# A change to a kernel

A Trainium2 kernel in Tile for eight cores. Each change is traced through the code before it is run; then its result is given, and at the end why.

## The inputs

From the reference program:

~~~python
kernel_name = 'mk_vit_tower_d1_tok_img768_r4_afa6cb'
~~~

The reference program's inputs, by name, type and shape, before any split over the cores:

~~~text
x: bfloat16 [8, 3, 128, 128]
L0_tok_ln_gamma: bfloat16 [3840]
L0_tok_ln_beta: bfloat16 [3840]
L0_tok_w: bfloat16 [3840, 192]
L0_tok_b: bfloat16 [192]
L0_attn_qkv_w: bfloat16 [576, 192]
L0_attn_qkv_b: bfloat16 [576]
L0_attn_out_w: bfloat16 [192, 192]
L0_attn_out_b: bfloat16 [192]
L0_ffn_router_w: bfloat16 [8, 192]
L0_ffn_w1: bfloat16 [8, 192, 768]
L0_ffn_b1: bfloat16 [8, 768]
L0_ffn_w2: bfloat16 [8, 768, 192]
L0_ffn_b2: bfloat16 [8, 192]
~~~

## The kernel

This version passes the check below.

~~~python
import numpy as np
import ml_dtypes
import concourse.bass as bass
import concourse.tile as tile
from concourse import mybir
ALU = mybir.AluOpType
ACT = mybir.ActivationFunctionType
AX = mybir.AxisListType
BF = mybir.dt.bfloat16
F32 = mybir.dt.float32
U32 = mybir.dt.uint32
ET = mybir.EngineType
def input_shard_spec():
    return {"x": (("core_a", "core_b", "hbm"), None, None, None)}
def _mult_mask():
    m = np.zeros((18, 18), np.float32)
    m[1:17, 1:17] += 1
    m[1:17, 0:16] += 1
    m[1:17, 2:18] += 1
    m[0:16, 1:17] += 1
    m[2:18, 1:17] += 1
    return m
def _consts():
    cols = {}
    parts = []
    pos = 0
    def add(name, arr):
        nonlocal pos
        full = np.zeros((128, arr.shape[1]), np.float32)
        full[: arr.shape[0]] = arr
        cols[name] = (pos, arr.shape[0], arr.shape[1])
        parts.append(full)
        pos += arr.shape[1]
    add("ident", np.eye(128, dtype=np.float32))
    tok = np.arange(64)
    j = tok % 8
    add("vcol", np.stack([j > 0, j < 7], 1).astype(np.float32))
    hd = np.arange(96) // 16
    add("hm", (hd[:, None] == np.arange(6)[None]).astype(np.float32))
    NA = pos
    add("mult", np.tile(_mult_mask().reshape(1, 324), (64, 1)))
    hs = np.arange(120) // 10
    blk = (hs[:, None] == (np.arange(192) // 16)[None]).astype(np.float32)
    add("ones", blk)
    add("vblk", blk * (np.arange(120) % 10 < 8)[:, None])
    neg = -1e30
    msk = np.zeros((64, 12, 10), np.float32)
    msk[:, :, 0:8] = np.where((np.arange(8) * 8)[None] <= tok[:, None], 0.0, neg)[:, None, :]
    msk[:, :, 8] = np.where((tok == 0) | ((tok - 1) % 8 == 0), neg, 0.0)[:, None]
    msk[:, :, 9] = np.where(tok % 8 == 0, neg, 0.0)[:, None]
    add("msk", msk.reshape(64, 120))
    add("fold", 0.5 * np.tile(np.eye(64, dtype=np.float32), (2, 1)))
    add("iota", np.tile(np.arange(8, dtype=np.float32)[None], (128, 1)))
    return np.concatenate(parts, 1).astype(ml_dtypes.bfloat16), cols, NA
def kernel(tc, ins, outs):
    nc = tc.nc
    x = ins["x"]
    out = outs[0]
    carr, cols, NA = _consts()
    NC = carr.shape[1]
    cdram = nc.inline_tensor(carr)
    with tc.sbuf_pool(name="big", bufs=1) as big, tc.sbuf_pool(name="sm", bufs=1) as sm, tc.psum_pool(name="ps", bufs=7) as pp:
        def psum(shape, dt=F32):
            return pp.tile(shape, dt, tag="ps", name="ps")
        T = big.tile([64, 3, 18 * 128], BF, name="T")
        wz = big.tile([128, 512], BF, name="wz")
        cst = big.tile([128, NC], BF, name="cst")
        def C(name):
            p, r, w = cols[name]
            return cst[0:r, p : p + w]
        xh = x.tensor if hasattr(x, "tensor") else x
        def xsrc(c, i, ni, j, nj, q0, q1):
            off = c * 16384 + i * 2048 + j * 16 + q0 - 129
            return bass.AP(xh, off, [[2048, ni], [16, nj], [1, q1 - q0]])
        def xsrc3(i, j, nj, q0, q1):
            off = i * 2048 + j * 16 + q0 - 129
            return bass.AP(xh, off, [[16, nj], [16384, 3], [1, q1 - q0]])
        END = 17 * 128 + 18
        G = sm.tile([128, 2, 15], BF, name="G")
        Bt = sm.tile([128, 2, 15], BF, name="Bt")
        W = big.tile([128, 30, 192], BF, name="W")
        wq = sm.tile([96, 6, 192], BF, name="wq")
        wo = sm.tile([96, 2, 192], BF, name="wo")
        rw = sm.tile([8, 192], BF, name="rw")
        WT = sm.tile([97, 2, 768], BF, name="WT")
        brow = sm.tile([67, 192], BF, name="brow")
        b2t = sm.tile([8, 192], BF, name="b2t")
        w1t = big.tile([97, 8, 2, 768], BF, name="w1t")
        w2t = big.tile([128, 8, 3, 384], BF, name="w2t")
        n1T = sm.tile([97, 2, 65], BF, name="n1T")
        oT = sm.tile([97, 2, 64], BF, name="oT")
        n2T = sm.tile([97, 2, 64], BF, name="n2T")
        n8 = sm.tile([97, 2, 12, 10], BF, name="n8")
        eps = sm.tile([64, 1], F32, name="eps")
        ident = C("ident")
        i64 = cst[0:64, 0:64]
        pwarm = pp.tile([128, 512], F32, tag="pw", name="pwarm", bufs=1)
        def warm(n, cols_=512):
            for _ in range(n):
                nc.tensor.matmul(pwarm[:, 0:cols_], lhsT=wz[:, 0:128], rhs=wz[:, 0:cols_], start=True, stop=True)
        with tc.manual_schedule():
            nc.vector.memset(T[32:64, :, 17 * 128 : 17 * 128 + 18], 0.0)
            nc.vector.memset(T[32:64, :, 16 * 128 + 17 : 16 * 128 + 18], 0.0)
            nc.vector.memset(T[0:8, :, 0:18], 0.0)
            nc.vector.memset(T[0:8, :, 128:129], 0.0)
            nc.vector.memset(wz[:], 0.0)
            for c in range(3):
                nc.sync.dma_start(out=T[8:56, c, 0:END], in_=xsrc(c, 1, 6, 0, 8, 0, END))
            nc.scalar.dma_start(out=T[56:63, :, 0 : 16 * 128 + 18], in_=xsrc3(7, 0, 7, 0, 16 * 128 + 18))
            nc.scalar.dma_start(out=T[1:8, :, 128:END], in_=xsrc3(0, 1, 7, 128, END))
            nc.scalar.preload_act_table_set("natural_log_exp_and_others")
            nc.gpsimd.dma_start(out=T[63:64, :, 0 : 16 * 128 + 17], in_=xsrc3(7, 7, 1, 0, 16 * 128 + 17))
            nc.gpsimd.dma_start(out=T[0:1, :, 129:END], in_=xsrc3(0, 0, 1, 129, END))
            nc.gpsimd.dma_start(out=cst[:, 0:NA], in_=cdram[:, 0:NA])
            wsrc = ins["L0_tok_w"].rearrange("(a b c k) e -> b a c (k e)", a=8, b=2, c=16)
            kt = []
            for pl in range(2):
                for k0 in (0, 6, 12):
                    k1 = min(k0 + 6, 15)
                    kt += list(range(pl * 15 + k0, pl * 15 + k1))
                    nc.sync.dma_start(out=W[:, pl * 15 + k0 : pl * 15 + k1, :], in_=wsrc[pl][:, :, k0 * 192 : k1 * 192])
            for dst, nm in ((G, "L0_tok_ln_gamma"), (Bt, "L0_tok_ln_beta")):
                src = ins[nm].rearrange("(a b c k) -> b a c k", a=8, b=2, c=16)
                for pl in range(2):
                    nc.gpsimd.dma_start(out=dst[:, pl, :], in_=src[pl])
            nc.gpsimd.dma_start(out=cst[:, NA:NC], in_=cdram[:, NA:NC])
            nc.gpsimd.memset(brow[64:67, :], 0.0)
            nc.gpsimd.dma_start(out=brow[66:67, :], in_=ins["L0_tok_b"].rearrange("(o e) -> o e", o=1))
            nc.sync.dma_start(out=wq[:], in_=ins["L0_attn_qkv_w"].rearrange("(p t) e -> p t e", t=6))
            nc.sync.dma_start(out=wo[:], in_=ins["L0_attn_out_w"].rearrange("(p t) e -> p t e", t=2))
            for e in range(8):
                nc.sync.dma_start(out=w1t[0:96, e], in_=ins["L0_ffn_w1"][e].rearrange("(t c) f -> c t f", t=2))
                nc.sync.dma_start(out=w2t[:, e], in_=ins["L0_ffn_w2"][e].rearrange("(a p b) c -> p a (b c)", a=3, b=2))
            warm(10)
            Tv = T[:].rearrange("p c (r w) -> p c r w", w=128)
            D = big.tile([64, 3, 3, 2, 144], BF, name="D")
            A = big.tile([64, 3, 324], F32, name="A")
            Av = A[:].rearrange("p c (r w) -> p c r w", w=18)
            junk = big.tile([64, 3, 324], F32, name="junk")
            jv = junk[:].rearrange("p c (r w) -> p c r w", w=18)
            multb = C("mult").rearrange("p (r w) -> p r w", w=18)
            s1 = sm.tile([64, 3], F32, name="s1")
            s2 = sm.tile([64, 3], F32, name="s2")
            X = big.tile([128, 30, 67], BF, name="X")
            SH = [(1, 1), (1, 0), (1, 2), (0, 1), (2, 1)]
            Xc = X[:].rearrange("p (g c) m -> p c g m", c=3)
            Gc = G[:].rearrange("p a (s c) -> p c (a s)", c=3)
            for c in range(3):
                for v in (1, 0, 2):
                    if v == 0:
                        ec = Tv[:, c, 1:17, 0:18:17]
                        nc.vector.tensor_tensor(out=ec, in0=ec, in1=C("vcol").unsqueeze(1).to_broadcast([64, 16, 2]), op=ALU.mult)
                    o = D[:, c, v].rearrange("p a (r w) -> p a r w", w=16)
                    i = Tv[:, c].rearrange("p (r a) w -> p a r w", a=2)[:, :, :, v : v + 16]
                    if v == 2:
                        nc.scalar.copy(o, i)
                    else:
                        nc.vector.tensor_copy(o, i)
            def st1(c):
                nc.vector.scalar_tensor_tensor(out=Av[:, c], in0=Tv[:, c, :, 0:18], scalar=1.0 / 3840, in1=multb, op0=ALU.mult, op1=ALU.mult, accum_out=s1[:, c : c + 1])
            def st2(c):
                nc.vector.scalar_tensor_tensor(out=jv[:, c], in0=Tv[:, c, :, 0:18], scalar=1.0, in1=Av[:, c], op0=ALU.mult, op1=ALU.mult, accum_out=s2[:, c : c + 1])
            def setup_small():
                nc.gpsimd.memset(eps[:], 1e-5)
                nc.gpsimd.memset(n8[:], 0.0)
                nc.gpsimd.memset(n1T[:, :, 0:1], 0.0)
                nc.gpsimd.memset(n1T[96:97, :, :], 1.0)
                nc.gpsimd.memset(oT[96:97, :, :], 1.0)
                nc.gpsimd.memset(n2T[96:97, :, :], 1.0)
                nc.gpsimd.tensor_copy(X[:, :, 64:66], G[:].rearrange("p a k -> p (a k)").unsqueeze(2).to_broadcast([128, 30, 2]))
                nc.gpsimd.tensor_copy(X[:, :, 66:67], Bt[:].rearrange("p a k -> p (a k)").unsqueeze(2))
                nc.gpsimd.dma_start(out=rw[:], in_=ins["L0_ffn_router_w"][:, :])
                nc.gpsimd.dma_start(out=WT[96:97, 1, 0:576], in_=ins["L0_attn_qkv_b"].rearrange("(o t) -> o t", o=1))
                nc.gpsimd.dma_start(out=WT[96:97, 1, 576:768], in_=ins["L0_attn_out_b"].rearrange("(o t) -> o t", o=1))
                nc.gpsimd.dma_start(out=w1t[96:97, :, 1, :], in_=ins["L0_ffn_b1"].rearrange("(o e) f -> o e f", o=1))
                nc.gpsimd.dma_start(out=b2t[:], in_=ins["L0_ffn_b2"][:, :])
            setup_small()
            for c in range(3):
                px = psum([128, 10, 64], BF)
                for g in range(10):
                    pl, s = g // 5, g % 5
                    r0, w0 = SH[s]
                    r = r0 + pl
                    nc.tensor.transpose(px[:, g, :], D[:, c, w0, r % 2, (r // 2) * 16 : (r // 2) * 16 + 128], i64)
                nc.vector.tensor_tensor(
                    out=Xc[:, c, :, 0:64],
                    in0=px[:],
                    in1=Gc[:, c].unsqueeze(2).to_broadcast([128, 10, 64]),
                    op=ALU.mult,
                )
            for c in range(3):
                st1(c)
            mean = sm.tile([64, 1], F32, name="mean")
            nc.vector.tensor_reduce(out=mean[:], in_=s1[:], axis=AX.X, op=ALU.add)
            st2(0)
            st = sm.tile([64, 3], BF, name="st")
            nc.vector.tensor_scalar(out=st[:, 0:1], in0=mean[:], scalar1=-1.0, scalar2=None, op0=ALU.mult)
            msq = sm.tile([64, 1], F32, name="msq")
            nc.vector.tensor_mul(msq[:], mean[:], mean[:])
            st2(1)
            nc.vector.scalar_tensor_tensor(out=st[:, 1:2], in0=mean[:], scalar=-1.0, in1=st[:, 0:1], op0=ALU.mult, op1=ALU.subtract)
            st2(2)
            ex2 = sm.tile([64, 1], F32, name="ex2")
            nc.vector.tensor_reduce(out=ex2[:], in_=s2[:], axis=AX.X, op=ALU.add)
            var = sm.tile([64, 1], F32, name="var")
            nc.vector.tensor_scalar(out=var[:], in0=ex2[:], scalar1=msq[:], scalar2=0.0, op0=ALU.subtract, op1=ALU.max)
            lnv = sm.tile([64, 1], F32, name="lnv")
            nc.scalar.activation(lnv[:], var[:], ACT.Ln, bias=eps[:])
            nc.scalar.activation(st[:, 2:3], lnv[:], ACT.Exp, scale=0.5)
            r2 = sm.tile([64, 1], F32, name="r2")
            nc.scalar.activation(r2[:], lnv[:], ACT.Exp, scale=-1.0)
            lnr = sm.tile([64, 1], F32, name="lnr")
            nc.scalar.mul(lnr[:], lnv[:], -0.5)
            r1 = sm.tile([64, 1], F32, name="r1")
            nc.scalar.activation(r1[:], lnv[:], ACT.Exp, scale=-0.5)
            acc = psum([67, 192])
            psd = psum([67, 64], BF)
            srow = sm.tile([67, 64], BF, name="srow")
            for n, k in enumerate(kt):
                nc.tensor.matmul(acc[:], lhsT=X[:, k, :], rhs=W[:, k, :], start=(n == 0), stop=(n == 29))
            nc.tensor.transpose(psd[64:67, :], st[:], i64)
            nc.scalar.copy(srow[64:67, :], psd[64:67, :])
            brow2 = sm.tile([67, 192], BF, name="brow2")
            nc.vector.tensor_add(brow2[64:67, :], acc[64:67, :], brow[64:67, :])
            nc.tensor.matmul(acc[0:64, :], lhsT=srow[64:67, :], rhs=brow2[64:67, :], start=False, stop=True, skip_group_check=True)
            def layernorm(src, name, scale=1.0, bias=0.0):
                bs = sm.tile([64, 6], F32, name=name + "bs")
                nc.vector.bn_stats(out=bs[:], in_=src)
                mv = sm.tile([64, 2], F32, name=name + "mv")
                nc.vector.bn_aggr(out=mv[:], in_=bs[:])
                lv = sm.tile([64, 1], F32, name=name + "lv")
                rs = sm.tile([64, 1], F32, name=name + "rs")
                nc.scalar.activation(lv[:], mv[:, 1:2], ACT.Ln, bias=eps[:], scale=scale)
                nc.scalar.activation(rs[:], lv[:], ACT.Exp, scale=-0.5, bias=bias)
                u = sm.tile([64, 192], BF, name=name + "u")
                nc.vector.tensor_scalar(out=u[:], in0=src, scalar1=mv[:, 0:1], scalar2=None, op0=ALU.subtract)
                return u, rs
            def normT(u, rs, name):
                dg = sm.tile([64, 64], BF, name=name + "dg")
                nc.vector.tensor_scalar(out=dg[:], in0=i64, scalar1=rs[:], scalar2=None, op0=ALU.mult)
                p = psum([96, 2, 64])
                for t in range(2):
                    nc.tensor.matmul(p[:, t, :], lhsT=u[:, t * 96 : t * 96 + 96], rhs=dg[:], start=True, stop=True)
                return p
            u1, rs1 = layernorm(acc[0:64, :], "ln1", scale=r2[:], bias=lnr[:])
            pws = []
            for t in range(2):
                pw = psum([96, 6, 96], BF)
                for k in range(6):
                    nc.tensor.transpose(pw[:, k, :], wq[:, k, t * 96 : t * 96 + 96], ident[0:96, 0:96])
                pws.append(pw)
            wtv = WT[0:96].rearrange("c t (p k) -> c t k p", k=6)
            p1 = normT(u1, rs1, "ln1")
            nc.scalar.copy(WT[0:96, 0, 0:576].rearrange("c (p k) -> c k p", k=6), pws[0][:])
            nc.vector.tensor_copy(n1T[0:96, :, 1:65], p1[:])
            nc.vector.tensor_copy(WT[0:96, 1, 0:576].rearrange("c (p k) -> c k p", k=6), pws[1][:])
            for t in range(2):
                nc.gpsimd.tensor_copy(n8[:, t, :, 0:8], n1T[:, t, 1:65:8].unsqueeze(1).to_broadcast([97, 12, 8]))
            def mm(o, lhs, rhs, start=True):
                for t in range(2):
                    kk = 96 + t
                    nc.tensor.matmul(o, lhsT=lhs(t, kk), rhs=rhs(t, kk), start=start and t == 0, stop=t == 1)
            def wt(a, b):
                return lambda t, kk: WT[0:kk, t, a:b]
            def ncol(a, b, st=1):
                return lambda t, kk: n1T[0:kk, t, a:b:st]
            sc = psum([64, 12, 10])
            scf = sc[:].rearrange("p h s -> p (h s)")
            nc.tensor.matmul(scf, lhsT=i64, rhs=C("msk"), start=True, stop=False, skip_group_check=True)
            pk = psum([96, 2, 65])
            pq = psum([96, 2, 64])
            for g in range(2):
                mm(pk[:, g, :], wt(192 + g * 96, 288 + g * 96), ncol(0, 65))
            for g in range(2):
                mm(pq[:, g, :], wt(g * 96, g * 96 + 96), ncol(1, 65))
            kb = sm.tile([96, 2, 6, 8], BF, name="kb")
            nc.vector.tensor_tensor(
                out=kb[:],
                in0=pk[:, :, 1:65:8].unsqueeze(2).to_broadcast([96, 2, 6, 8]),
                in1=C("hm").unsqueeze(1).unsqueeze(3).to_broadcast([96, 2, 6, 8]),
                op=ALU.mult,
            )
            qT = sm.tile([96, 2, 64], BF, name="qT")
            nc.scalar.mul(qT[:], pq[:], 0.25)
            prodT = sm.tile([96, 2, 2, 64], BF, name="prodT")
            for t in range(2):
                nc.vector.tensor_tensor(out=prodT[:, :, t, :], in0=pk[:, :, t : t + 64], in1=qT[:], op=ALU.mult)
            pvv = psum([64, 2, 192])
            mm(pvv[:, 0, :], ncol(0, 64), wt(384, 576))
            mm(pvv[:, 1, :], ncol(1, 65), wt(384, 576))
            for g in range(2):
                nc.tensor.matmul(
                    sc[:, 6 * g : 6 * g + 6, 0:8], lhsT=qT[:, g, :], rhs=kb[:, g].rearrange("p h s -> p (h s)"),
                    start=False, stop=False, skip_group_check=True,
                )
            for t in range(2):
                for g in range(2):
                    nc.tensor.matmul(
                        sc[:, 6 * g : 6 * g + 6, 8 + t], lhsT=prodT[:, g, t, :], rhs=C("hm"),
                        start=False, stop=True, skip_group_check=True,
                    )
            hh = sm.tile([64, 2, 192], BF, name="hh")
            nc.scalar.activation(hh[:, 0, :], acc[0:64, :], ACT.Copy, scale=r1[:])
            pv8 = psum([120, 192])
            mm(pv8[:], lambda t, kk: n8[0:kk, t].rearrange("p a b -> p (a b)"), wt(384, 576))
            warm(1)
            mx = sm.tile([64, 12], F32, name="mx")
            nc.vector.tensor_reduce(out=mx[:], in_=sc[:], axis=AX.X, op=ALU.max)
            sd = sm.tile([64, 12, 10], F32, name="sd")
            nc.vector.tensor_tensor(out=sd[:], in0=sc[:], in1=mx[:].unsqueeze(2).to_broadcast([64, 12, 10]), op=ALU.subtract)
            ex = sm.tile([64, 12, 10], BF, name="ex")
            nc.scalar.activation(ex[:], sd[:], ACT.Exp)
            vb = sm.tile([120, 192], BF, name="vb")
            nc.vector.tensor_tensor(out=vb[:], in0=pv8[:], in1=C("vblk"), op=ALU.mult)
            pwo = psum([96, 2, 2, 96], BF)
            for t in range(2):
                for k in range(2):
                    nc.tensor.transpose(pwo[:, t, k, :], wo[:, k, t * 96 : t * 96 + 96], ident[0:96, 0:96])
            pr = psum([96, 2, 8], BF)
            for t in range(2):
                nc.tensor.transpose(pr[:, t, :], rw[:, t * 96 : t * 96 + 96], ident[0:8, 0:8])
            pa = psum([120, 64], BF)
            nc.tensor.transpose(pa[:], ex[:].rearrange("p h s -> p (h s)"), i64)
            eT = sm.tile([120, 64], BF, name="eT")
            nc.scalar.copy(eT[:], pa[:])
            tt = sm.tile([64, 2, 12, 16], BF, name="tt")
            nc.vector.tensor_tensor(
                out=tt[:],
                in0=pvv[:].rearrange("p t (h d) -> p t h d", d=16),
                in1=ex[:, :, 8:10].rearrange("p h t -> p t h").unsqueeze(3).to_broadcast([64, 2, 12, 16]),
                op=ALU.mult,
            )
            ttf = tt[:].rearrange("p t h d -> p t (h d)")
            po = psum([96, 2, 64])
            pden = psum([96, 2, 64])
            sl = [slice(96 * g, 96 * g + 96) for g in range(2)]
            for g in range(2):
                nc.tensor.matmul(pden[:, g, :], lhsT=C("ones")[:, sl[g]], rhs=eT[:], start=True, stop=True)
            rden = sm.tile([96, 2, 64], F32, name="rden")
            nc.vector.reciprocal(rden[:], pden[:])
            for t in range(2):
                nc.scalar.copy(WT[0:96, t, 576:768].rearrange("c (p k) -> c k p", k=2), pwo[:, t])
            for g in range(2):
                nc.tensor.matmul(po[:, g, :], lhsT=vb[:, sl[g]], rhs=eT[:], start=True, stop=False)
                nc.tensor.matmul(po[:, g, :], lhsT=ttf[:, 0, sl[g]], rhs=i64, start=False, stop=False)
                nc.tensor.matmul(po[:, g, :], lhsT=ttf[:, 1, sl[g]], rhs=i64, start=False, stop=True)
            nc.vector.tensor_tensor(out=oT[0:96], in0=po[:], in1=rden[:], op=ALU.mult)
            nc.vector.scalar_tensor_tensor(out=hh[:, 1, :], in0=acc[0:64, :], scalar=r1[:], in1=hh[:, 0, :], op0=ALU.mult, op1=ALU.subtract)
            pout = psum([64, 192])
            nc.tensor.matmul(pout[:], lhsT=i64, rhs=hh[:, 0, :], start=True, stop=False)
            nc.tensor.matmul(pout[:], lhsT=oT[0:96, 0, :], rhs=WT[0:96, 0, 576:768], start=False, stop=False)
            nc.tensor.matmul(pout[:], lhsT=oT[0:97, 1, :], rhs=WT[0:97, 1, 576:768], start=False, stop=False)
            nc.tensor.matmul(pout[:], lhsT=i64, rhs=hh[:, 1, :], start=False, stop=True)
            rT = sm.tile([96, 2, 8], BF, name="rT")
            nc.scalar.copy(rT[:], pr[:])
            u2, rs2 = layernorm(pout[:], "ln2")
            nc.scalar.preload_act_table_set("gelu_and_others")
            warm(3)
            p2 = normT(u2, rs2, "ln2")
            nc.vector.tensor_copy(n2T[0:96], p2[:])
            h2 = sm.tile([64, 192], F32, name="h2")
            nc.scalar.copy(h2[:], pout[:])
            hTs = {}
            def phase_a(e):
                ph = psum([128, 6, 64])
                for k in range(6):
                    a, b = k // 2, k % 2
                    cs = slice(a * 256 + b, a * 256 + b + 255, 2)
                    for t in range(2):
                        kk = 96 + t
                        nc.tensor.matmul(ph[:, k, :], lhsT=w1t[0:kk, e, t, cs], rhs=n2T[0:kk, t, :], start=t == 0, stop=t == 1)
                hT = big.tile([128, 6, 64], BF, name="hT", tag="hT", bufs=6)
                nc.scalar.activation(hT[:], ph[:], ACT.Gelu)
                hTs[e] = hT
            accs = [None]
            def phase_b(pr_):
                py = psum([128, 192])
                for k in range(6):
                    a, b = k // 2, k % 2
                    for z in range(2):
                        nc.tensor.matmul(
                            py[64 * z : 64 * z + 64, :],
                            lhsT=hTs[2 * pr_ + z][:, k, :],
                            rhs=w2t[:, 2 * pr_ + z, a, b * 192 : b * 192 + 192],
                            start=(k == 0),
                            stop=(k == 5),
                        )
                na = sm.tile([128, 192], BF if pr_ == 3 else F32, name="acc%d" % pr_)
                if accs[0] is None:
                    nc.vector.tensor_scalar(out=na[:], in0=py[:], scalar1=gp[:, pr_ : pr_ + 1], scalar2=None, op0=ALU.mult)
                else:
                    nc.vector.scalar_tensor_tensor(out=na[:], in0=py[:], scalar=gp[:, pr_ : pr_ + 1], in1=accs[0][:], op0=ALU.mult, op1=ALU.add)
                accs[0] = na
            phase_a(0)
            lg = psum([128, 8])
            for hf in range(2):
                for t in range(2):
                    nc.tensor.matmul(lg[hf * 64 : hf * 64 + 64, :], lhsT=n2T[0:96, t, :], rhs=rT[:, t, :], start=t == 0, stop=t == 1)
            phase_a(1)
            lgs = sm.tile([128, 8], F32, name="lgs")
            nc.vector.tensor_copy(lgs[:], lg[:])
            m8 = sm.tile([128, 8], F32, name="m8")
            nc.vector.max(out=m8[:], in_=lgs[:])
            dl = sm.tile([128, 1], F32, name="dl")
            nc.vector.tensor_tensor(out=dl[:], in0=m8[:, 1:2], in1=m8[:, 0:1], op=ALU.subtract)
            th = sm.tile([128, 1], F32, name="th")
            nc.scalar.activation(th[:], dl[:], ACT.Tanh, scale=0.5)
            ix = sm.tile([128, 8], U32, name="ix")
            nc.vector.max_index(out=ix[:], in_max=m8[:], in_values=lgs[:])
            ixf = sm.tile([128, 2], F32, name="ixf")
            nc.vector.tensor_copy(ixf[:], ix[:, 0:2])
            mk0 = sm.tile([128, 8], F32, name="mk0")
            nc.vector.tensor_scalar(out=mk0[:], in0=C("iota"), scalar1=ixf[:, 0:1], scalar2=None, op0=ALU.is_equal)
            ms = sm.tile([128, 8], F32, name="ms")
            nc.vector.scalar_tensor_tensor(out=ms[:], in0=C("iota"), scalar=ixf[:, 1:2], in1=mk0[:], op0=ALU.is_equal, op1=ALU.add)
            md = sm.tile([128, 8], F32, name="md")
            nc.vector.scalar_tensor_tensor(out=md[:], in0=C("iota"), scalar=ixf[:, 1:2], in1=mk0[:], op0=ALU.is_equal, op1=ALU.subtract)
            gp = sm.tile([128, 4], F32, name="gp")
            for hf in range(2):
                s_ = slice(hf * 64, hf * 64 + 64)
                nc.vector.scalar_tensor_tensor(out=gp[s_, :], in0=md[s_, hf::2], scalar=th[s_, :], in1=ms[s_, hf::2], op0=ALU.mult, op1=ALU.add)
            gb = sm.tile([64, 8], BF, name="gb")
            nc.vector.scalar_tensor_tensor(out=gb[:], in0=md[0:64, :], scalar=th[0:64, :], in1=ms[0:64, :], op0=ALU.mult, op1=ALU.add)
            phase_a(2)
            phase_a(3)
            phase_b(0)
            pg = psum([8, 64], BF)
            nc.tensor.transpose(pg[:], gb[:], i64)
            gT = sm.tile([8, 64], BF, name="gT")
            nc.vector.tensor_scalar(out=gT[:], in0=pg[:], scalar1=0.5, scalar2=None, op0=ALU.mult)
            phase_a(4)
            phase_a(5)
            phase_b(1)
            phase_a(6)
            phase_a(7)
            phase_b(2)
            fin = psum([64, 192])
            nc.tensor.matmul(fin[:], lhsT=gT[:], rhs=b2t[:], start=True, stop=False)
            phase_b(3)
            nc.tensor.matmul(fin[:], lhsT=C("fold"), rhs=accs[0][:], start=False, stop=True)
            mine = sm.tile([64, 192], BF, name="mine")
            nc.vector.tensor_add(mine[:], h2[:], fin[:])
        every = sm.tile([64, 8, 192], BF, name="every")
        with tc.collective(replica_groups=[list(range(8))], shared_outs=[every[:]], sems=1) as cc:
            (recv,) = cc.sems
            cc.remote_dma_broadcast_einops(every[:], mine[:], remote_sem=recv, repeat="R p f -> S p R f")
            cc.wait_inc(recv, 16, acquire=[every[:]])
        nc.sync.dma_start(out=out.rearrange("r t e -> t r e"), in_=every[:])
~~~

## The check

Each version is built for the chip and then run in the instruction-level simulator with its race detector on. The run must end, and the outputs must be finite and agree with the reference within bounds. A version can fail by a data race, a semaphore race, a deadlock, NaN or inf, wrong values, a read of memory that it has not written, or a refusal by the build. The simulator fills memory that was never written with NaN and refuses most reads of bytes that still belong to an earlier tile. Tile gives a tile its slot at its first write; tiles of one tag take their slots in the order in which the code first writes them, while other ready work may be reordered; a deadlock over slots is found when the kernel is built. The race detector takes semaphore waits and drains, with what follows from them, as order. Queue order serves between TensorE's matmuls and transposes, except in the row-tile case below; on another engine it does not order a compute instruction's write after an earlier compute instruction's read, whatever the distance. It also counts as data races, when nothing orders them, two engines on one PSUM bank and 32-partition quadrant, reads included; two matmuls from different row tiles of one tiling mode into one bank and quadrant; and two Pool instructions in which different Q7 cores both read or both write the same 16 partitions, the cores being counted from each operand's start partition. A wait on an engine's compute instruction covers its earlier compute instructions. Most reads of SBUF or PSUM bytes last written under another tensor's name are refused, padding included.

## Change 1, to the kernel above

~~~diff
--- before.py
+++ after.py
@@ -12,14 +12,6 @@
 ET = mybir.EngineType
 def input_shard_spec():
     return {"x": (("core_a", "core_b", "hbm"), None, None, None)}
-def _mult_mask():
-    m = np.zeros((18, 18), np.float32)
-    m[1:17, 1:17] += 1
-    m[1:17, 0:16] += 1
-    m[1:17, 2:18] += 1
-    m[0:16, 1:17] += 1
-    m[2:18, 1:17] += 1
-    return m
 def _consts():
     cols = {}
     parts = []
@@ -37,8 +29,8 @@
     add("vcol", np.stack([j > 0, j < 7], 1).astype(np.float32))
     hd = np.arange(96) // 16
     add("hm", (hd[:, None] == np.arange(6)[None]).astype(np.float32))
+    add("sgn", np.tile(np.array([[1, -1, -1, 1, 1]], np.float32), (64, 1)))
     NA = pos
-    add("mult", np.tile(_mult_mask().reshape(1, 324), (64, 1)))
     hs = np.arange(120) // 10
     blk = (hs[:, None] == (np.arange(192) // 16)[None]).astype(np.float32)
     add("ones", blk)
@@ -104,25 +96,29 @@
             nc.vector.memset(T[0:8, :, 0:18], 0.0)
             nc.vector.memset(T[0:8, :, 128:129], 0.0)
             nc.vector.memset(wz[:], 0.0)
+            mult = sm.tile([64, 18, 18], BF, name="mult")
+            nc.vector.memset(mult[:], 0.0)
+            nc.vector.memset(mult[:, 0:18:17, 1:17], 1.0)
+            nc.vector.memset(mult[:, 1:17, 0:18:17], 1.0)
+            nc.vector.memset(mult[:, 1:17, 1:17], 3.0)
+            nc.vector.memset(mult[:, 1:17, 2:16], 4.0)
+            nc.vector.memset(mult[:, 2:16, 1:17], 4.0)
+            nc.vector.memset(mult[:, 2:16, 2:16], 5.0)
             for c in range(3):
                 nc.sync.dma_start(out=T[8:56, c, 0:END], in_=xsrc(c, 1, 6, 0, 8, 0, END))
             nc.scalar.dma_start(out=T[56:63, :, 0 : 16 * 128 + 18], in_=xsrc3(7, 0, 7, 0, 16 * 128 + 18))
             nc.scalar.dma_start(out=T[1:8, :, 128:END], in_=xsrc3(0, 1, 7, 128, END))
+            for dst, nm in ((G, "L0_tok_ln_gamma"), (Bt, "L0_tok_ln_beta")):
+                nc.scalar.dma_start(out=dst[:], in_=ins[nm].rearrange("(a b c k) -> a c b k", a=8, b=2, c=16))
             nc.scalar.preload_act_table_set("natural_log_exp_and_others")
             nc.gpsimd.dma_start(out=T[63:64, :, 0 : 16 * 128 + 17], in_=xsrc3(7, 7, 1, 0, 16 * 128 + 17))
             nc.gpsimd.dma_start(out=T[0:1, :, 129:END], in_=xsrc3(0, 0, 1, 129, END))
             nc.gpsimd.dma_start(out=cst[:, 0:NA], in_=cdram[:, 0:NA])
             wsrc = ins["L0_tok_w"].rearrange("(a b c k) e -> b a c (k e)", a=8, b=2, c=16)
-            kt = []
             for pl in range(2):
                 for k0 in (0, 6, 12):
                     k1 = min(k0 + 6, 15)
-                    kt += list(range(pl * 15 + k0, pl * 15 + k1))
                     nc.sync.dma_start(out=W[:, pl * 15 + k0 : pl * 15 + k1, :], in_=wsrc[pl][:, :, k0 * 192 : k1 * 192])
-            for dst, nm in ((G, "L0_tok_ln_gamma"), (Bt, "L0_tok_ln_beta")):
-                src = ins[nm].rearrange("(a b c k) -> b a c k", a=8, b=2, c=16)
-                for pl in range(2):
-                    nc.gpsimd.dma_start(out=dst[:, pl, :], in_=src[pl])
             nc.gpsimd.dma_start(out=cst[:, NA:NC], in_=cdram[:, NA:NC])
             nc.gpsimd.memset(brow[64:67, :], 0.0)
             nc.gpsimd.dma_start(out=brow[66:67, :], in_=ins["L0_tok_b"].rearrange("(o e) -> o e", o=1))
@@ -134,13 +130,10 @@
             warm(10)
             Tv = T[:].rearrange("p c (r w) -> p c r w", w=128)
             D = big.tile([64, 3, 3, 2, 144], BF, name="D")
-            A = big.tile([64, 3, 324], F32, name="A")
-            Av = A[:].rearrange("p c (r w) -> p c r w", w=18)
-            junk = big.tile([64, 3, 324], F32, name="junk")
-            jv = junk[:].rearrange("p c (r w) -> p c r w", w=18)
-            multb = C("mult").rearrange("p (r w) -> p r w", w=18)
-            s1 = sm.tile([64, 3], F32, name="s1")
-            s2 = sm.tile([64, 3], F32, name="s2")
+            jp = big.tile([64, 3, 18, 18], BF, name="jp")
+            ja = big.tile([64, 3, 16, 16], BF, name="ja")
+            mean = sm.tile([64, 1], F32, name="mean")
+            s2p = sm.tile([64, 5], F32, name="s2p")
             X = big.tile([128, 30, 67], BF, name="X")
             SH = [(1, 1), (1, 0), (1, 2), (0, 1), (2, 1)]
             Xc = X[:].rearrange("p (g c) m -> p c g m", c=3)
@@ -156,10 +149,15 @@
                         nc.scalar.copy(o, i)
                     else:
                         nc.vector.tensor_copy(o, i)
-            def st1(c):
-                nc.vector.scalar_tensor_tensor(out=Av[:, c], in0=Tv[:, c, :, 0:18], scalar=1.0 / 3840, in1=multb, op0=ALU.mult, op1=ALU.mult, accum_out=s1[:, c : c + 1])
-            def st2(c):
-                nc.vector.scalar_tensor_tensor(out=jv[:, c], in0=Tv[:, c, :, 0:18], scalar=1.0, in1=Av[:, c], op0=ALU.mult, op1=ALU.mult, accum_out=s2[:, c : c + 1])
+            wins = (
+                (Tv[:, :, 1:17, 1:17], 5.0),
+                (Tv[:, :, 1:17:15, 1:17], 1.0),
+                (Tv[:, :, 1:17, 1:17:15], 1.0),
+                (Tv[:, :, 0:18:17, 1:17], 1.0),
+                (Tv[:, :, 1:17, 0:18:17], 1.0),
+            )
+            for n, (wv, wgt) in enumerate(wins):
+                nc.scalar.activation(ja[:, :, 0 : wv.shape[2], 0 : wv.shape[3]], wv, ACT.Square, scale=float(np.sqrt(wgt / 3840)), accum_out=s2p[:, n : n + 1])
             def setup_small():
                 nc.gpsimd.memset(eps[:], 1e-5)
                 nc.gpsimd.memset(n8[:], 0.0)
@@ -182,26 +180,25 @@
                     r0, w0 = SH[s]
                     r = r0 + pl
                     nc.tensor.transpose(px[:, g, :], D[:, c, w0, r % 2, (r // 2) * 16 : (r // 2) * 16 + 128], i64)
+                warm(1)
                 nc.vector.tensor_tensor(
                     out=Xc[:, c, :, 0:64],
                     in0=px[:],
                     in1=Gc[:, c].unsqueeze(2).to_broadcast([128, 10, 64]),
                     op=ALU.mult,
                 )
-            for c in range(3):
-                st1(c)
-            mean = sm.tile([64, 1], F32, name="mean")
-            nc.vector.tensor_reduce(out=mean[:], in_=s1[:], axis=AX.X, op=ALU.add)
-            st2(0)
+            nc.vector.scalar_tensor_tensor(
+                out=jp[:], in0=Tv[:, :, :, 0:18], scalar=1.0 / 3840, in1=mult[:].unsqueeze(1).to_broadcast([64, 3, 18, 18]),
+                op0=ALU.mult, op1=ALU.mult, accum_out=mean[:],
+            )
             st = sm.tile([64, 3], BF, name="st")
             nc.vector.tensor_scalar(out=st[:, 0:1], in0=mean[:], scalar1=-1.0, scalar2=None, op0=ALU.mult)
             msq = sm.tile([64, 1], F32, name="msq")
             nc.vector.tensor_mul(msq[:], mean[:], mean[:])
-            st2(1)
+            ex2 = sm.tile([64, 1], F32, name="ex2")
+            s2j = sm.tile([64, 5], F32, name="s2j")
+            nc.vector.scalar_tensor_tensor(out=s2j[:], in0=s2p[:], scalar=1.0, in1=C("sgn"), op0=ALU.mult, op1=ALU.mult, accum_out=ex2[:])
             nc.vector.scalar_tensor_tensor(out=st[:, 1:2], in0=mean[:], scalar=-1.0, in1=st[:, 0:1], op0=ALU.mult, op1=ALU.subtract)
-            st2(2)
-            ex2 = sm.tile([64, 1], F32, name="ex2")
-            nc.vector.tensor_reduce(out=ex2[:], in_=s2[:], axis=AX.X, op=ALU.add)
             var = sm.tile([64, 1], F32, name="var")
             nc.vector.tensor_scalar(out=var[:], in0=ex2[:], scalar1=msq[:], scalar2=0.0, op0=ALU.subtract, op1=ALU.max)
             lnv = sm.tile([64, 1], F32, name="lnv")
@@ -216,7 +213,7 @@
             acc = psum([67, 192])
             psd = psum([67, 64], BF)
             srow = sm.tile([67, 64], BF, name="srow")
-            for n, k in enumerate(kt):
+            for n, k in enumerate([s * 3 + c for c in range(3) for s in range(5)] + list(range(15, 30))):
                 nc.tensor.matmul(acc[:], lhsT=X[:, k, :], rhs=W[:, k, :], start=(n == 0), stop=(n == 29))
             nc.tensor.transpose(psd[64:67, :], st[:], i64)
             nc.scalar.copy(srow[64:67, :], psd[64:67, :])
@@ -242,18 +239,25 @@
                 for t in range(2):
                     nc.tensor.matmul(p[:, t, :], lhsT=u[:, t * 96 : t * 96 + 96], rhs=dg[:], start=True, stop=True)
                 return p
-            u1, rs1 = layernorm(acc[0:64, :], "ln1", scale=r2[:], bias=lnr[:])
             pws = []
             for t in range(2):
                 pw = psum([96, 6, 96], BF)
                 for k in range(6):
                     nc.tensor.transpose(pw[:, k, :], wq[:, k, t * 96 : t * 96 + 96], ident[0:96, 0:96])
                 pws.append(pw)
-            wtv = WT[0:96].rearrange("c t (p k) -> c t k p", k=6)
+            pwo = psum([96, 2, 2, 96], BF)
+            for t in range(2):
+                for k in range(2):
+                    nc.tensor.transpose(pwo[:, t, k, :], wo[:, k, t * 96 : t * 96 + 96], ident[0:96, 0:96])
+            pr = psum([96, 2, 8], BF)
+            for t in range(2):
+                nc.tensor.transpose(pr[:, t, :], rw[:, t * 96 : t * 96 + 96], ident[0:8, 0:8])
+            nc.scalar.copy(WT[0:96, 0, 0:576].rearrange("c (p k) -> c k p", k=6), pws[0][:])
+            u1, rs1 = layernorm(acc[0:64, :], "ln1", scale=r2[:], bias=lnr[:])
+            warm(1)
             p1 = normT(u1, rs1, "ln1")
-            nc.scalar.copy(WT[0:96, 0, 0:576].rearrange("c (p k) -> c k p", k=6), pws[0][:])
+            nc.scalar.copy(WT[0:96, 1, 0:576].rearrange("c (p k) -> c k p", k=6), pws[1][:])
             nc.vector.tensor_copy(n1T[0:96, :, 1:65], p1[:])
-            nc.vector.tensor_copy(WT[0:96, 1, 0:576].rearrange("c (p k) -> c k p", k=6), pws[1][:])
             for t in range(2):
                 nc.gpsimd.tensor_copy(n8[:, t, :, 0:8], n1T[:, t, 1:65:8].unsqueeze(1).to_broadcast([97, 12, 8]))
             def mm(o, lhs, rhs, start=True):
@@ -303,7 +307,7 @@
             nc.scalar.activation(hh[:, 0, :], acc[0:64, :], ACT.Copy, scale=r1[:])
             pv8 = psum([120, 192])
             mm(pv8[:], lambda t, kk: n8[0:kk, t].rearrange("p a b -> p (a b)"), wt(384, 576))
-            warm(1)
+            warm(3)
             mx = sm.tile([64, 12], F32, name="mx")
             nc.vector.tensor_reduce(out=mx[:], in_=sc[:], axis=AX.X, op=ALU.max)
             sd = sm.tile([64, 12, 10], F32, name="sd")
@@ -312,13 +316,6 @@
             nc.scalar.activation(ex[:], sd[:], ACT.Exp)
             vb = sm.tile([120, 192], BF, name="vb")
             nc.vector.tensor_tensor(out=vb[:], in0=pv8[:], in1=C("vblk"), op=ALU.mult)
-            pwo = psum([96, 2, 2, 96], BF)
-            for t in range(2):
-                for k in range(2):
-                    nc.tensor.transpose(pwo[:, t, k, :], wo[:, k, t * 96 : t * 96 + 96], ident[0:96, 0:96])
-            pr = psum([96, 2, 8], BF)
-            for t in range(2):
-                nc.tensor.transpose(pr[:, t, :], rw[:, t * 96 : t * 96 + 96], ident[0:8, 0:8])
             pa = psum([120, 64], BF)
             nc.tensor.transpose(pa[:], ex[:].rearrange("p h s -> p (h s)"), i64)
             eT = sm.tile([120, 64], BF, name="eT")
@@ -336,30 +333,31 @@
             sl = [slice(96 * g, 96 * g + 96) for g in range(2)]
             for g in range(2):
                 nc.tensor.matmul(pden[:, g, :], lhsT=C("ones")[:, sl[g]], rhs=eT[:], start=True, stop=True)
-            rden = sm.tile([96, 2, 64], F32, name="rden")
-            nc.vector.reciprocal(rden[:], pden[:])
+            nc.vector.scalar_tensor_tensor(out=hh[:, 1, :], in0=acc[0:64, :], scalar=r1[:], in1=hh[:, 0, :], op0=ALU.mult, op1=ALU.subtract)
             for t in range(2):
                 nc.scalar.copy(WT[0:96, t, 576:768].rearrange("c (p k) -> c k p", k=2), pwo[:, t])
             for g in range(2):
                 nc.tensor.matmul(po[:, g, :], lhsT=vb[:, sl[g]], rhs=eT[:], start=True, stop=False)
                 nc.tensor.matmul(po[:, g, :], lhsT=ttf[:, 0, sl[g]], rhs=i64, start=False, stop=False)
                 nc.tensor.matmul(po[:, g, :], lhsT=ttf[:, 1, sl[g]], rhs=i64, start=False, stop=True)
-            nc.vector.tensor_tensor(out=oT[0:96], in0=po[:], in1=rden[:], op=ALU.mult)
-            nc.vector.scalar_tensor_tensor(out=hh[:, 1, :], in0=acc[0:64, :], scalar=r1[:], in1=hh[:, 0, :], op0=ALU.mult, op1=ALU.subtract)
+            warm(1, 256)
+            nc.vector.tensor_tensor(out=oT[0:96], in0=po[:], in1=pden[:], op=ALU.divide)
             pout = psum([64, 192])
             nc.tensor.matmul(pout[:], lhsT=i64, rhs=hh[:, 0, :], start=True, stop=False)
+            nc.tensor.matmul(pout[:], lhsT=i64, rhs=hh[:, 1, :], start=False, stop=False)
             nc.tensor.matmul(pout[:], lhsT=oT[0:96, 0, :], rhs=WT[0:96, 0, 576:768], start=False, stop=False)
-            nc.tensor.matmul(pout[:], lhsT=oT[0:97, 1, :], rhs=WT[0:97, 1, 576:768], start=False, stop=False)
-            nc.tensor.matmul(pout[:], lhsT=i64, rhs=hh[:, 1, :], start=False, stop=True)
+            nc.tensor.matmul(pout[:], lhsT=oT[0:97, 1, :], rhs=WT[0:97, 1, 576:768], start=False, stop=True)
             rT = sm.tile([96, 2, 8], BF, name="rT")
             nc.scalar.copy(rT[:], pr[:])
             u2, rs2 = layernorm(pout[:], "ln2")
             nc.scalar.preload_act_table_set("gelu_and_others")
-            warm(3)
+            warm(5)
             p2 = normT(u2, rs2, "ln2")
             nc.vector.tensor_copy(n2T[0:96], p2[:])
-            h2 = sm.tile([64, 192], F32, name="h2")
-            nc.scalar.copy(h2[:], pout[:])
+            warm(1)
+            h2 = sm.tile([64, 2, 192], BF, name="h2")
+            nc.scalar.copy(h2[:, 0, :], pout[:])
+            fin = psum([32, 2, 192])
             hTs = {}
             def phase_a(e):
                 ph = psum([128, 6, 64])
@@ -419,6 +417,7 @@
             for hf in range(2):
                 s_ = slice(hf * 64, hf * 64 + 64)
                 nc.vector.scalar_tensor_tensor(out=gp[s_, :], in0=md[s_, hf::2], scalar=th[s_, :], in1=ms[s_, hf::2], op0=ALU.mult, op1=ALU.add)
+            nc.vector.tensor_tensor(out=h2[:, 1, :], in0=pout[:], in1=h2[:, 0, :], op=ALU.subtract)
             gb = sm.tile([64, 8], BF, name="gb")
             nc.vector.scalar_tensor_tensor(out=gb[:], in0=md[0:64, :], scalar=th[0:64, :], in1=ms[0:64, :], op0=ALU.mult, op1=ALU.add)
             phase_a(2)
@@ -434,15 +433,20 @@
             phase_a(6)
             phase_a(7)
             phase_b(2)
-            fin = psum([64, 192])
-            nc.tensor.matmul(fin[:], lhsT=gT[:], rhs=b2t[:], start=True, stop=False)
+            for par in range(2):
+                nc.tensor.matmul(fin[:, par, :], lhsT=gT[:, par::2], rhs=b2t[:], start=par == 0, stop=False, skip_group_check=True)
+                for z in range(2):
+                    nc.tensor.matmul(fin[:, par, :], lhsT=cst[0:64, par:64:2], rhs=h2[:, z, :], start=False, stop=False, skip_group_check=True)
             phase_b(3)
-            nc.tensor.matmul(fin[:], lhsT=C("fold"), rhs=accs[0][:], start=False, stop=True)
-            mine = sm.tile([64, 192], BF, name="mine")
-            nc.vector.tensor_add(mine[:], h2[:], fin[:])
-        every = sm.tile([64, 8, 192], BF, name="every")
-        with tc.collective(replica_groups=[list(range(8))], shared_outs=[every[:]], sems=1) as cc:
-            (recv,) = cc.sems
-            cc.remote_dma_broadcast_einops(every[:], mine[:], remote_sem=recv, repeat="R p f -> S p R f")
-            cc.wait_inc(recv, 16, acquire=[every[:]])
-        nc.sync.dma_start(out=out.rearrange("r t e -> t r e"), in_=every[:])
+            fold = C("fold")
+            for par in range(2):
+                nc.tensor.matmul(fin[:, par, :], lhsT=fold[:, par::2], rhs=accs[0][:], start=False, stop=True, skip_group_check=True)
+            mine = sm.tile([32, 2, 192], BF, name="mine")
+            nc.vector.tensor_copy(mine[:, 0, :], fin[:, 0, :])
+            nc.scalar.copy(mine[:, 1, :], fin[:, 1, :])
+            every = sm.tile([32, 8, 384], BF, name="every")
+            with tc.collective(replica_groups=[list(range(8))], shared_outs=[every[:]], sems=1) as cc:
+                (recv,) = cc.sems
+                cc.remote_dma_broadcast_einops(every[:], mine[:].rearrange("p a e -> p (a e)"), remote_sem=recv, repeat="R p f -> S p R f")
+                cc.wait_inc(recv, 16, acquire=[every[:]])
+            nc.sync.dma_start(out=out.rearrange("r (p t) e -> p r (t e)", t=2), in_=every[:])
~~~

### Trace

1. The hunks, in order.
   - `_mult_mask` and the `mult` constant go; `sgn` [64,5] joins the first constant block.
   - An SBUF tile `mult` [64,18,18] is built by eight VectorE memsets.
   - G and Bt arrive by one ScalarE-queue DMA each; `kt` goes.
   - `A`, `junk`, `s1`, `s2` give way to `jp`, `ja`, `mean`, `s2p`; five ScalarE `Square` activations with `accum_out` replace `st2`, and one VectorE instruction replaces `st1`.
   - The order of the 30 patch matmuls changes.
   - `pwo` and `pr` (tag `ps`) are first written earlier; copies move; the number of `warm` matmuls changes.
   - `rden` goes; `oT` becomes a divide of `po` by `pden`.
   - The `pout` matmuls are reordered; `h2` becomes a bf16 pair [64,2,192].
   - `fin` becomes [32,2,192], and `mine`/`every` become 32 partitions; the collective moves inside the manual schedule.

2. Does `mult` equal the removed mask? The removed mask gives (1,1): centre, left, up = 3; (1,8): centre, left, right, up = 4; (8,8): 5; (0,8): 1; (0,0): 0. The memsets end with rows 0 and 17 at 1, columns 0 and 17 at 1, inner corners 3, inner edges 4, and `mult[:, 2:16, 2:16]` at 5. Equal everywhere, and the first memset covers all bytes before the instruction that reads them.

3. Do the squares agree? Weights are 5 over 1..16 by 1..16, minus rows {1,16}, minus columns {1,16}, plus rows {0,17} and columns {0,17}. Corner 5-1-1=3, edge 4, border 1. The scale sqrt(w/3840), squared, gives w/3840, and 3840 = 3·5·256. The signs `[1, -1, -1, 1, 1]` match the window order. The windows are read after the `vcol` multiply, as the removed lines did. Each of the five columns of `s2p` is written before `in0=s2p[:]`.

4. Is the merged VectorE instruction well formed? Shapes are [64,3,18,18] for in0, in1 (step 0 over c) and out. In T the c step is 18·128, so c and row merge to 54 rows of step 128; `mult` merges to 3 by 324; `jp` is contiguous. Each reduces to at most two free dims, the count that the removed per-channel instruction used for in0.

5. G: "a c b k" puts partition a·16+c and free (b,k) in place, which equals the two removed DMAs. The patch order for c=0 is k = 0,3,6,9,12, for c=1 it is 1,4,7,10,13, for c=2 it is 2,5,8,11,14, then 15..29: all 30, with n==0 and n==29 as start and stop.

6. Could the early `pwo` and `pr` lock up the seven slots? First writes: acc, psd, pw0, pw1, pwo, pr, p1 fill seven. `sc` takes psd's slot, freed by the `srow` copy. pk, pq, pvv take those of pw0, pw1, p1, freed by copies that wait on nothing later. Live then: acc, pwo, pr, sc, pk, pq, pvv = 7. pv8 needs pq (freed by `qT`) or pk (freed by `prodT`); both readers precede it and need nothing from it. pa takes the other. pden takes sc's after `sd`, and po takes pa's, pv8's or pvv's, all read earlier. pout can have acc's after `hh[:, 1, :]`. No cycle.

7. pout now stays live until the `h2[:, 1, :]` subtract, which stands behind `gp` and so behind `th`. The live tiles before it are pout, ph0, lg, ph1 and a departing p2: at most five of seven. The Tanh follows two Gelus whose matmuls need no slot from pout. This closes too.

8. Does `fin` accumulate properly? It occupies 2·192·4 = 1536 bytes, one bank, quadrant 0. par 0 has start set, clearing the bits of that bank and quadrant; columns 192..383 then have clear bits, so par 1's first matmul overwrites, as the Trainium skill's PSUM page states for groups on disjoint columns. K is 8, 64, 128, all from partition 0, hence no other row tile. Row p of par holds token 2p+par through `gT[:, par::2]`, `cst[0:64, par:64:2]` and `fold[:, par::2]`; `out.rearrange("r (p t) e -> p r (t e)")` agrees.

9. The two evacuations of `fin` run on VectorE and ScalarE from one bank; dependency tracking by bank within a tensor serializes them. `mine` is wholly written before the broadcast, and `recv` still waits for 16.

10. The divide: which memories do its inputs lie in? The line is `nc.vector.tensor_tensor(out=oT[0:96], in0=po[:], in1=pden[:], op=ALU.divide)`. `po = psum([96, 2, 64])` and `pden = psum([96, 2, 64])` are both PSUM tiles in two banks. The removed code first took `nc.vector.reciprocal(rden[:], pden[:])` into SBUF, so only `po` came from PSUM. The Trainium skill's PSUM page says a VectorE instruction may take at most one tensor input from PSUM; on trn2 a second one reads as zeros, with no error from the chip.

11. Is there an exemption? The page excludes pointer scalars and the match-value pairs; `pden[:]` is a full [96,2,64] tensor and the op is a plain `tensor_tensor`. Other two-input instructions comply: `prodT` pairs pk with SBUF `qT`, `vb` pairs pv8 with a constant, the `h2` subtract pairs pout with SBUF `h2`, and `hh` pairs acc with `hh`. The divide alone breaks the rule. If it were let through as the chip does it, po/0 would give inf or NaN in `oT`.

12. Weighing. Arithmetic, slots, banks and output layout close. The divide with two PSUM tensor inputs is certain on every schedule and is an operand placement that the hardware forbids. A rule of that kind is met first when the instruction is built, so a refusal is forecast; a simulator imitating the zeros would show inf or NaN instead. Which of these applies is not settled by the printed lines.

Verdict before the run: the build refuses it (chance of passing: 24 in 100).

### Result

The version was refused by the build.

~~~text
AssertionError: tensor_tensor: in0 and in1 cannot both be in PSUM; an instruction reads at most one non-scalar input from PSUM (copy one to SBUF first)
~~~

## Trying a fix

Step 10 found this fault: the message's in0 and in1 are `po[:]` and `pden[:]` in the `ALU.divide` line. One of the two must reach SBUF first; here `rden` returns and `oT` multiplies. No other printed line has two PSUM inputs.

~~~diff
--- before.py
+++ after.py
@@ -334,4 +334,6 @@
             for g in range(2):
                 nc.tensor.matmul(pden[:, g, :], lhsT=C("ones")[:, sl[g]], rhs=eT[:], start=True, stop=True)
+            rden = sm.tile([96, 2, 64], F32, name="rden")
+            nc.vector.reciprocal(rden[:], pden[:])
             nc.vector.scalar_tensor_tensor(out=hh[:, 1, :], in0=acc[0:64, :], scalar=r1[:], in1=hh[:, 0, :], op0=ALU.mult, op1=ALU.subtract)
             for t in range(2):
@@ -342,5 +344,5 @@
                 nc.tensor.matmul(po[:, g, :], lhsT=ttf[:, 1, sl[g]], rhs=i64, start=False, stop=True)
             warm(1, 256)
-            nc.vector.tensor_tensor(out=oT[0:96], in0=po[:], in1=pden[:], op=ALU.divide)
+            nc.vector.tensor_tensor(out=oT[0:96], in0=po[:], in1=rden[:], op=ALU.mult)
             pout = psum([64, 192])
             nc.tensor.matmul(pout[:], lhsT=i64, rhs=hh[:, 0, :], start=True, stop=False)
~~~

Each patched instruction has one PSUM tensor input, and both forms passed in the kernel before the change. `rden` adds 512 bytes per partition, less than `A` and `junk` gave back, and `pden` leaves its slot earlier, so the slot count holds. The refusal stopped the build before the later lines: the interleaved `fin` groups and the collective inside the manual schedule are untried and carry most of the risk. Chance of passing: 82 in 100.

The patched version was refused by the build.

~~~text
ValueError: Unable to balance aps with more than 3 dims for APs G_107 and L0_tok_ln_gamma with shapes [128, 2, 1, 15] and [8, 16, 2, 15]; aps [[30, 128], [15, 2], [1, 1], [1, 15]] and [[480, 8], [15, 16], [240, 2], [1, 15]]
Generated at kernel.py:112
ant_traceback:   File "test.py", line 543, in test_kernel
_ret = kernel(tc, ins, outs)
File "kernel.py", line 112, in kernel
nc.scalar.dma_start(out=dst[:], in_=ins[nm].rearrange("(a b c k) -> a c b k", a=8, b=2, c=16))
I-144: ACT DMACopy wait:S[DMAHW3_88]>=16 out=[sym_ap(G_107)] in=[sym_ap(L0_tok_ln_gamma)] queue=qActDynamicHW mode=Copy oob_is_err=True cce_op=AluOpType.bypass single_packet=False ant_dge_precooked=False  update:S[DMAHW3_88]+=16 layer=timed_kernel
~~~

### A second try, on top of the first

The run shows the two-PSUM refusal gone and a second fault that it hid. The message gives G as 128 partitions by 2 by 15 and `L0_tok_ln_gamma` as [8, 16, 2, 15] with steps 480, 15, 240, 1. In "(a b c k) -> a c b k" the lengths 8, 2, 16, 15 give a step 480, b 240, c 15, k 1. With c before b no neighbouring pair merges, as 16·15 is 240 but b follows c, so four dims remain and the limit is 3. Change 1 set this off by joining the two DMAs per tensor; Bt has the same form. A repair must fix b per DMA, which leaves [480, 8], [15, 16], [1, 15]. The loop over `pl` returns for both tensors, on the ScalarE queue and at the place the change chose.

~~~diff
--- before.py
+++ after.py
@@ -110,5 +110,7 @@
             nc.scalar.dma_start(out=T[1:8, :, 128:END], in_=xsrc3(0, 1, 7, 128, END))
             for dst, nm in ((G, "L0_tok_ln_gamma"), (Bt, "L0_tok_ln_beta")):
-                nc.scalar.dma_start(out=dst[:], in_=ins[nm].rearrange("(a b c k) -> a c b k", a=8, b=2, c=16))
+                src = ins[nm].rearrange("(a b c k) -> b a c k", a=8, b=2, c=16)
+                for pl in range(2):
+                    nc.scalar.dma_start(out=dst[:, pl, :], in_=src[pl])
             nc.scalar.preload_act_table_set("natural_log_exp_and_others")
             nc.gpsimd.dma_start(out=T[63:64, :, 0 : 16 * 128 + 17], in_=xsrc3(7, 7, 1, 0, 16 * 128 + 17))
~~~

Each of the four DMAs now has three source dims, the form the kernel before the change used from another queue, and together they write all 30 columns of G and Bt. The other changed DMA, the store of `every`, has 32 by 8 by 384, three dims. What stays untried is the simulation itself: the shared bank of `fin`, the squares' accumulator outputs and the collective's new place. These weigh moderately. Chance of passing: 84 in 100.

The patched version passed the check.

The last run confirms that both refusals are gone and that the whole version builds and passes in simulation; it was not run on a chip. The patch cures both faults. The second try says that a repair must fix b per DMA; that is one way and not the only one, since fixing a would also leave three source dims, [15, 16], [240, 2] and [1, 15], at the price of eight DMAs per tensor. The patch gives up two parts of the change: the divide without `rden`, and the single DMA each for G and Bt. The ScalarE queue for them is kept. The squares, `fin` and the moved collective passed together; no run tested one alone.

## Why change 1 failed

A VectorE instruction may take at most one tensor input from PSUM; the Trainium skill's PSUM page gives the rule. The changed line divides `po[:]` by `pden[:]`, two full tensors that both come from `psum`. Before the change the reciprocal into SBUF `rden` kept the multiply within the rule.

The runs showed a second rule: a DMA whose two access patterns still need more than three dims after merging is refused. Fixing b with `src[pl]` had kept each DMA for G and Bt at three.

On a chip. The build refuses this version, so no program exists and nothing reaches a chip.

The trace in hindsight. The forecast was right. Steps 10 and 11 decided it: both operands of the divide were traced to `psum`, and the exemptions were ruled out.

Step 1 is false where it says `mult` is built "by eight VectorE memsets". The added lines hold seven: one of 0.0, two of 1.0, one of 3.0, two of 4.0 and one of 5.0.

Step 5 checked where the joined DMA puts G's elements, but not how many dims its source pattern needs. That second fault showed only once the divide was mended.

Step 12 left open whether the build enforces the PSUM rule; the message settles that it does. The patched version passed with the slot, bank and layout changes of steps 2 to 9 in place, apart from the joined DMA of step 5.

To carry over. When a change folds a reciprocal and a multiply into one two-input VectorE instruction, check in which memory each operand lies, since the removed intermediate may have been what kept the second input out of PSUM. When it joins DMAs, count the dims that are left after merging as well as the elements.
